# Path alignment to context rows, normalisation, projection and a top-two expert layer

A Trainium2 kernel in raw Bass, and a series of changes to it. Each change is traced through the code, then its result is given.

The kernel aligns 100 rows of each of 8 batches with 361 context rows, adds the aligned context, normalises and projects it, and sends every row through two of eight experts. Routing gives each token copy a place in one of `NT` = 20 tiles of `ST` = 128 slots; the tensor engine multiplies a slot match by per-copy marks in `bank[0]`, which yields each slot's token number and weight. The pool engine gathers rows of `normed` into the two halves of `row_in` and scatters `scaled` into `out` with an accumulating DMA. The tensor engine runs the expert products, the scalar engine the activations, and the vector engine the elementwise work and the final scaling. Engines are ordered by counted semaphores such as `s_index`, `s_in_t`, `s_down`, `s_o` and `s_added`, and dependent vector instructions by `link` on `s_v`.

## The inputs

The reference program's inputs, by name, type and shape:

~~~text
x: float32 [8, 100, 256]
ctx_1024: float32 [8, 361, 256]
L0_ffn_ln1_g: float32 [256]
L0_ffn_ln1_b: float32 [256]
L0_ffn_attn_w: float32 [256, 256]
L0_ffn_ln2_g: float32 [256]
L0_ffn_ln2_b: float32 [256]
L0_ffn_gate_w: float32 [8, 256]
L0_ffn_gate_proj: float32 [8, 1024, 256]
L0_ffn_up_proj: float32 [8, 1024, 256]
L0_ffn_down_proj: float32 [8, 256, 1024]
~~~

## The kernel

This version passes the check below. Parts that the changes do not touch are left out, as marked.

~~~python
from contextlib import ExitStack
import concourse.bass as bass
from concourse import mybir
F32 = mybir.dt.float32
BF16 = mybir.dt.bfloat16
U32 = mybir.dt.uint32
I32 = mybir.dt.int32
ALU = mybir.AluOpType
ACT = mybir.ActivationFunctionType
AX_X = mybir.AxisListType.X
NB = 8
J = 100
NI = 361
H = 256
HC = H // 128
F = 1024
FC = F // 128
NE = 8
BR = 25
KB = 16
NK = -(-NI // BR)
CB = 4
CR = CB * BR
NC = -(-NI // CR)
ROWS = [min(CR, NI - c * CR) for c in range(NC)]
BLOCKS = [min(CB, NK - c * CB) for c in range(NC)]
W = J + NK - 1
END_K, END_R = (NI - 1) // BR, (NI - 1) % BR
G = 4
PG = NB // 2
LAG = [0, 1, 2, 3, 4]
BIG = 1e30
EPS = 1e-5
RING = 3
TOP = 2
ST = 128
NT = (TOP * NB * J + NE * (ST - 1)) // ST
MT = -(-NB * J // ST)
EW = 3 * HC * F
def align_and_route(nc, x, ctx_t, ctx_n, ln, attn_t, gate_t, gate_proj, up_proj, down_proj, out):
    with ExitStack() as stack:
        def sb(name, shape, dt=F32):
            return stack.enter_context(nc.sbuf_tensor(name, shape, dt))
        def sem(name):
            return stack.enter_context(nc.semaphore(name))
        bank = [stack.enter_context(nc.psum_tensor(f"bank{i}", [128, 512], F32)) for i in range(8)]
        rows_out = nc.dram_tensor("distance_rows", (NK * BR, NB, J), F32, kind="Internal").ap()
        rows_back = nc.dram_tensor("path_rows", (NK * BR, NB, J), F32, kind="Internal").ap()
        normed = nc.dram_tensor("normed_rows", (NB * J, H), F32, kind="Internal").ap()
# ... lines 50 to 78 left out
        topf = sb("topf", [128, NB, 2])
        tops = sb("tops", [128, NB, 2])
        iota_e = sb("iota_e", [128, NE])
        picked = sb("picked", [128, TOP, NB, NE])
        chosen = sb("chosen", [128, NB, NE], BF16)
        before = sb("before", [128, ST], BF16)
        ones = sb("ones", [128, 128], BF16)
        count = sb("count", [128, NE])
# ... lines 87 to 90 left out
        ends = sb("ends", [128, NE])
        base = sb("base", [128, NE])
        place = sb("place", [128, NB, NE])
        hit = sb("hit", [128, TOP, NB, NE])
        placef = sb("placef", [128, TOP, NB])
        slot = sb("slot", [128, TOP, NB], U32)
        inner = sb("inner", [128, TOP, NB])
        outer = sb("outer", [128, TOP, NB])
        tile_no = sb("tile_no", [128, NT])
        passed = sb("passed", [128, NT, NE])
        tile_e = sb("tile_e", [128, NT])
        wrap = sb("wrap", [128, 2, NT])
        tile_w = sb("tile_w", [128, NT])
        table = sb("table", [1, 2, NT], I32)
        ends_i = sb("ends_i", [1, NE], I32)
        row_no = sb("row_no", [128, ST])
        tile_first = sb("tile_first", [128, NT])
        batch_at = sb("batch_at", [128, NB])
        row_at = sb("row_at", [128, 1])
        w_rest = sb("w_rest", [128, NB, TOP])
        w_part = sb("w_part", [128, 3, NB, TOP], BF16)
        part = sb("part", [128, 5, NT])
        behind = sb("behind", [128, 1])
        slot_w = sb("slot_w", [128, NT])
        slot_t = sb("slot_t", [128, NT])
        empty = sb("empty", [128, NT])
        fetch = sb("fetch", [128, NT], U32)
        target = sb("target", [128, NT], U32)
        flat = cost[:, :, :].rearrange("p s r -> p (s r)")
        act_g = flat[:, 0:1024].rearrange("p (q f) -> p q f", q=2)
        hid = flat[:, 1024:2048].rearrange("p (q f) -> p q f", q=2)
        row_in = flat[:, 2048:2560].rearrange("p (q h) -> p q h", q=2)
        flat = big[:, :, :].rearrange("p r w -> p (r w)")
        hidT = flat[:, 0:1024].rearrange("p (q f s) -> p q f s", q=2, f=4)
        tT = flat[:, 1024:1536].rearrange("p (q c s) -> p q c s", q=2, c=HC)
        scaled = flat[:, 1536:2048].rearrange("p (q h) -> p q h", q=2)
        ctxT = [shared[:, HC * NB * c * CR:HC * NB * (c * CR + ROWS[c])].rearrange("p (k b r) -> p k b r", k=HC, b=NB)
                for c in range(NC)]
        sq = cost[:, :, :].rearrange("p s r -> p (s r)")[:, 2048:2048 + H]
        xsq = cost[:, :, :].rearrange("p s r -> p (s r)")[:, BR + 1:BR + 1 + HC * NB * J].rearrange(
            "p (c b j) -> p c b j", c=HC, b=NB)
        bb = xn[0:CR, :, :].rearrange("p b h -> p (b h)")[:, 0:NB * J].rearrange("p (h n) -> p h n", h=2)
        half = shared[:, :].bitcast(BF16)
        NA = W * (BR + 1) * 2
        ups = half[:, 0:NA].rearrange("p (s r t) -> p s r t", s=W, t=2)
        goes = half[:, NA:2 * NA].rearrange("p (s r t) -> p s r t", s=W, t=2)
        spare = ctxn[:, :, :, :].rearrange("p c b h -> p (c b h)")
        zs = spare[:, 0:NB * H].rearrange("p (b h) -> p b h", b=NB)
        hs = spare[:, NB * H:2 * NB * H].rearrange("p (b h) -> p b h", b=NB)
        n = TOP * NB
        match = half[:, 0:n * ST].rearrange("p (n s) -> p n s", n=n)
        marks = half[:, n * ST:n * (ST + 5 * NT)].rearrange("p (n k t) -> p n k t", n=n, k=5)
        in_tile = half[:, n * (ST + 5 * NT):n * (ST + 6 * NT)].rearrange("p (n t) -> p n t", n=n)
        wflat = weights[:, :, :].rearrange("p r n -> p (r n)")
        s_x = sem("x_loaded")
        s_ct = [sem(f"ctx_t_loaded{c}") for c in range(NC)]
        s_cn = [sem(f"ctx_n_loaded{c}") for c in range(NC)]
        s_small = sem("small_loaded")
        s_w = [sem(f"expert_loaded{i}") for i in range(RING)]
        s_pool = sem("constants_ready")
        s_v = sem("vector_step")
        s_var = sem("variances_ready")
        s_std = sem("std_ready")
        s_norm = sem("normed_ready")
        s_tr = sem("transposed")
# ... lines 156 to 171 left out
        s_dev = [sem(f"deviations{n}") for n in range(3)]
        s_scale = [None, sem("scales1"), sem("scales2")]
        s_y = sem("second_norm")
        s_z = sem("third_norm")
# ... lines 176 to 184 left out
        s_dif = sem("gate_difference")
        s_sig = sem("gate_weights")
        s_gu = sem("gate_up_ready")
        s_silu = sem("silu_ready")
# ... lines 189 to 207 left out
        POOL_FIRST = 4
        POOL_EARLY = 7
        POOL_ALL = POOL_EARLY + 15
        COPIES = [(76, W), (44, 76), (12, 44), (8, 12), (4, 8), (0, 4)]
        D_BANK = [4, 5, 6, 7, 2, 3]
        @block.sync
        def _(sp):
            sp.dma_start(xs[0:J, :, :], x).then_inc(s_x, 16)
            for c in range(NC):
                n, o = ROWS[c], HC * NB * c * CR
                sp.dma_start(shared[:, o:o + HC * NB * n], ctx_t[:, o:o + HC * NB * n]).then_inc(s_ct[c], 16)
                sp.dma_start(ctxn[0:n, c, :, :], ctx_n[c * CR:c * CR + n, :, :]).then_inc(s_cn[c], 16)
            sp.dma_start(attn_w[:, :, :], attn_t).then_inc(s_small, 16)
# ... lines 221 to 229 left out
            def load_expert(e):
                r = weights[:, e % RING, :]
                n = HC * F
                sp.dma_start(r[:, 0:n], gate_proj[e]).then_inc(s_w[e % RING], 16)
                sp.dma_start(r[:, n:2 * n], up_proj[e]).then_inc(s_w[e % RING], 16)
                sp.dma_start(r[:, 2 * n:3 * n], down_proj[e]).then_inc(s_w[e % RING], 16)
            for e in range(RING):
                load_expert(e)
            def stage_path(c):
                sp.wait_ge(s_prow[c], 16 * BLOCKS[c])
                nr = BLOCKS[c] * BR
                sp.dma_start(stage[0:nr, c, :, :], rows_back[c * CR:c * CR + nr, :, :]).then_inc(s_unskew[c], 16)
# ... lines 242 to 254 left out
            sp.wait_ge(s_sum, PG)
            sp.dma_start(out[0:NB * J, :].rearrange("(b j) h -> j b h", b=NB), xs[0:J, :, :]).then_inc(s_init, 16)
            sp.wait_ge(s_table, 1)
            for e in range(RING, NE):
# ... lines 259 to 264 left out
        def _(pool):
# ... lines 266 to 268 left out
            pool.affine_select(out=ident[:, :], in_=ident[:, :], compare_op=ALU.not_equal, fill=1.0,
                               base=0, pattern=[[-1, 128]], channel_multiplier=1).then_inc(s_pool, 1)
            pool.memset(quarter[:, :], 0.25).then_inc(s_pool, 1)
            pool.memset(stage[:, NC - 1, :, :], 0.0).then_inc(s_pool, 1)
            pool.memset(big[:, :, :], BIG).then_inc(s_pool, 1)
            pool.memset(cost[:, 0, :], BIG).then_inc(s_pool, 1)
            pool.iota(iota_e[:, :], pattern=[[1, NE]], base=0, channel_multiplier=0,
                      allow_small_or_imprecise_dtypes=True).then_inc(s_pool, 1)
            pool.iota(steps[:, :], pattern=[[ST, MT]], base=0, channel_multiplier=0,
                      allow_small_or_imprecise_dtypes=True).then_inc(s_pool, 1)
            pool.iota(tile_no[:, :], pattern=[[1, NT]], base=0, channel_multiplier=0,
                      allow_small_or_imprecise_dtypes=True).then_inc(s_pool, 1)
            pool.memset(zero8[:, :], 0.0).then_inc(s_pool, 1)
            pool.memset(ones[:, :], 1.0).then_inc(s_pool, 1)
            pool.memset(before[:, :], 1.0).then_inc(s_pool, 1)
            pool.iota(row_no[:, :], pattern=[[1, ST]], base=0, channel_multiplier=0,
                      allow_small_or_imprecise_dtypes=True).then_inc(s_pool, 1)
            pool.iota(tile_first[:, :], pattern=[[ST, NT]], base=0, channel_multiplier=0,
                      allow_small_or_imprecise_dtypes=True).then_inc(s_pool, 1)
            pool.iota(batch_at[:, :], pattern=[[J, NB]], base=0, channel_multiplier=0,
                      allow_small_or_imprecise_dtypes=True).then_inc(s_pool, 1)
            pool.iota(row_at[:, :], pattern=[[0, 1]], base=1, channel_multiplier=1,
                      allow_small_or_imprecise_dtypes=True).then_inc(s_pool, 1)
            pool.iota(behind[:, :], pattern=[[0, 1]], base=NB * J + 1, channel_multiplier=1,
                      allow_small_or_imprecise_dtypes=True).then_inc(s_pool, 1)
            pool.wait_ge(s_pool, POOL_EARLY + 11)
            pool.affine_select(out=before[:, :], in_=before[:, :], compare_op=ALU.is_gt, fill=0.0,
                               base=0, pattern=[[1, ST]], channel_multiplier=-1).then_inc(s_pool, 1)
            pool.wait_ge(s_dot, 2 * NC)
            pool.memset(ups[:, :, :, 1], 1.0).then_inc(s_pool, 1)
            pool.memset(ups[:, W - 1, 0, 0:1], 0.0).then_inc(s_pool, 1)
            pool.memset(goes[:, W - 1, 0, 0:1], 0.0).then_inc(s_pool, 1)
            for g in range(PG):
                pool.wait_ge(s_h, g + 1)
                pool.tensor_tensor(xs[0:J, 2 * g:2 * g + 2, :], xs[0:J, 2 * g:2 * g + 2, :],
                                   hs[0:J, 2 * g:2 * g + 2, :], ALU.add).then_inc(s_sum, 1)
            def fetch_rows(t):
                if t >= 2:
                    pool.wait_ge(s_in_t, t - 1)
                pool.indirect_dma_start(row_in[:, t % 2, :], None, normed[:, :],
                                        bass.IndirectOffsetOnAxis(ap=fetch[:, t:t + 1], axis=0)
                                        ).then_inc(s_row[t % 2], 16)
            pool.wait_ge(s_saved, 16)
            pool.wait_ge(s_index, 1)
            for t in range(4):
                fetch_rows(t)
                if t == 1:
                    pool.wait_ge(s_init, 16)
            for t in range(NT):
                if t + 4 < NT:
                    fetch_rows(t + 4)
                pool.wait_ge(s_o, t + 1)
                if t:
                    pool.wait_ge(s_added, 16 * t)
                pool.indirect_dma_start(out[:, :], bass.IndirectOffsetOnAxis(ap=target[:, t:t + 1], axis=0),
                                        scaled[:, t % 2, :], None, compute_op=ALU.add).then_inc(s_added, 16)
            pool.wait_ge(s_added, 16 * NT)
        @block.scalar
        def _(act):
            act.wait_ge(s_var, 1)
            act.wait_ge(s_pool, POOL_FIRST)
            nc.scalar.activation(std[0:J, 0, :], mv[0:J, 0, :, 1], ACT.Sqrt, bias=eps[0:J, :]).then_inc(s_std, 1)
            for h in range(2):
                for c in range(HC):
                    act.wait_ge(s_tr, HC * h + c + 1)
                    nc.scalar.activation(xT[:, c, G * h:G * h + G, :],
                                         bank[2 * c + h][:, 0:G * J].rearrange("p (b j) -> p b j", b=G),
                                         ACT.Copy, scale=-2.0).then_inc(s_trc, 1)
            def row_norms(c):
                act.wait_ge(s_cn[c], 16)
                for b in range(NB):
                    if c + b:
                        act.wait_ge(s_aa, c * NB + b)
                    nc.scalar.activation(sq[0:ROWS[c], :], ctxn[0:ROWS[c], c, b, :], ACT.Square,
                                         accum_out=aa[0:ROWS[c], c, b:b + 1]).then_inc(s_aa, 1)
# ... lines 344 to 361 left out
            def deviation(n, g):
                act.wait_ge(s_mv[n], g + 1)
                nc.scalar.activation(std[0:J, n, 2 * g:2 * g + 2], mv[0:J, n, 2 * g:2 * g + 2, 1],
                                     ACT.Sqrt, bias=eps[0:J, :]).then_inc(s_dev[n], 1)
            def norm(n, g, src, ready):
                act.wait_ge(s_scale[n], g + 1)
                for b in (2 * g, 2 * g + 1):
                    last = nc.scalar.activation(zs[0:J, b, :], src[0:J, b, :], ACT.Identity,
                                                scale=rstd[0:J, n, b:b + 1], bias=shift[0:J, n, b:b + 1])
                last.then_inc(ready, 1)
            def copy_turned(g, first_bank, gain, turned, copied):
                act.wait_ge(turned, g + 1)
                for c in range(HC):
                    last = nc.scalar.activation(xT[:, c, 2 * g:2 * g + 2, :],
                                                bank[first_bank + g % 2][:, 2 * c * J:2 * (c + 1) * J].rearrange(
                                                    "p (b j) -> p b j", b=2),
                                                ACT.Identity, scale=ln_w[:, gain, c:c + 1],
                                                bias=ln_w[:, gain + 1, c:c + 1])
                last.then_inc(copied, 1)
# ... lines 381 to 401 left out
            act.wait_ge(s_dif, 1)
            nc.scalar.activation(tops[0:J, :, :], tops[0:J, :, :], ACT.Sigmoid).then_inc(s_sig, 1)
            def silu(n, q):
                act.wait_ge(s_gu, n + 1)
                if not isinstance(n, int) or n >= 2:
                    act.wait_ge(s_hid, n - 1)
                nc.scalar.activation(act_g[:, q, :], bank[q][:, :], ACT.Silu).then_inc(s_silu, 1)
            def copy_hidden(n, q):
                act.wait_ge(s_ht, n + 1)
                if not isinstance(n, int) or n >= 2:
                    act.wait_ge(s_down, n)
                nc.scalar.activation(hidT[:, q, :, :], bank[4 + q][:, :].rearrange("p (f j) -> p f j", f=4),
                                     ACT.Copy).then_inc(s_htc, 1)
            def tile(t, p):
                silu(2 * t + 1, 1)
                copy_hidden(2 * t, 0)
                silu(2 * t + 2, 0)
                copy_hidden(2 * t + 1, 1)
# ... lines 420 to 428 left out
        def _(dve):
            done = [0]
            def link(ins):
                done[0] += 1
                ins.then_inc(s_v, 1)
                dve.wait_ge(s_v, done[0])
# ... lines 435 to 444 left out
            for b in range(NB):
                nc.vector.tensor_scalar(xn[0:J, b, :], xs[0:J, b, :], mv[0:J, 0, b, 0:1], rstd[0:J, 0, b:b + 1],
                                        ALU.subtract, ALU.mult).then_inc(s_norm, 1)
            for h in range(2):
                for c in range(HC):
                    dve.wait_ge(s_trc, HC * h + c + 1)
                    v = xT[:, c, G * h:G * h + G, :]
                    nc.vector.tensor_tensor(xsq[:, c, G * h:G * h + G, :], v, v, ALU.mult).then_inc(s_xsq, 1)
            dve.wait_ge(s_pool, POOL_EARLY)
            for n in range(2 * NC):
# ... lines 455 to 466 left out
                v = stage[0:ROWS[c], c, G * h:G * h + G, :]
                nc.vector.tensor_scalar(v, v, 0.0, None, ALU.max).then_inc(s_sqd, 1)
            dve.wait_ge(s_pool, POOL_EARLY)
            nc.vector.memset(seed[:, :], 0.0)
# ... lines 471 to 502 left out
            for s in reversed(range(W)):
                if s < W - 1:
# ... lines 505 to 507 left out
                    nc.vector.tensor_tensor(step0.rearrange("p (r t) -> p r t", t=2), pair,
                                            goes[:, s + 1, 0:BR, :], ALU.mult).then_inc(s_v, 1)
                    done[0] += 2
                    dve.wait_ge(s_v, done[0])
                nc.vector.tensor_tensor_scan(trail[:, s, 1:2 * BR + 1],
                                             ups[:, s, 0:BR, :].rearrange("p r t -> p (r t)"), step0,
                                             trail[:, s, 0:1], ALU.mult, ALU.add).then_inc(s_back, 1)
                dve.wait_ge(s_back, W - s)
            def two(a, g):
                return a[0:J, 2 * g:2 * g + 2, :]
            def pair(i):
                return bank[i][0:J, :].rearrange("p (b h) -> p b h", b=2)
            for turn in range(PG + 4):
                g0, g1, g2, g3, g4 = (turn - n for n in LAG)
                if g0 < PG:
                    dve.wait_ge(s_exp, g0 + 1)
                    nc.vector.tensor_tensor(two(xs, g0), two(xs, g0), pair(4 + g0), ALU.add).then_inc(s_x2, 1)
                for n, g in ((0, g1), (1, g2), (2, g4)):
                    if 0 <= g < PG:
# ... lines 527 to 530 left out
                for n, g in ((1, g2), (2, g4)):
                    if 0 <= g < PG:
                        dve.wait_ge(s_mv[n], g + 1)
                        nc.vector.scalar_tensor_tensor(shift[0:J, n, 2 * g:2 * g + 2], mv[0:J, n, 2 * g:2 * g + 2, 0], -1.0,
                                                       rstd[0:J, n, 2 * g:2 * g + 2], ALU.mult, ALU.mult
                                                       ).then_inc(s_scale[n], 1)
                if 0 <= g1 < PG:
                    dve.wait_ge(s_mv[0], g1 + 1)
                    for b in (2 * g1, 2 * g1 + 1):
                        nc.vector.tensor_scalar(xn[0:J, b, :], xs[0:J, b, :], mv[0:J, 0, b, 0:1], rstd[0:J, 0, b:b + 1],
                                                ALU.subtract, ALU.mult).then_inc(s_y, 1)
                if g0 < PG:
                    dve.wait_ge(s_x2, g0 + 1)
                    for b in (2 * g0, 2 * g0 + 1):
                        last = nc.vector.bn_stats(out=bn6[0:J, 0, b, :], in_=xs[0:J, b, :])
                if 0 <= g3 < PG:
                    dve.wait_ge(s_att, g3 + 1)
                    dve.wait_ge(s_exp, PG)
                    nc.vector.tensor_tensor(two(hs, g3), two(xn, g3), pair(4 + g3 % 2), ALU.add).then_inc(s_h, 1)
                if 0 <= g1 < PG:
                    dve.wait_ge(s_y, 2 * g1 + 2)
# ... lines 552 to 564 left out
            dve.wait_ge(s_log, PG)
            link(nc.vector.tensor_copy(logit[0:J, :, :], bank[6][0:J, 0:NB * NE].rearrange("p (b e) -> p b e", b=NB)))
            for b in range(NB):
                last = nc.vector.max(out=top[0:J, b, :], in_=logit[0:J, b, :])
            link(last)
            for b in range(NB):
                nc.vector.max_index(out=topi[0:J, b, :], in_max=top[0:J, b, :], in_values=logit[0:J, b, :])
            nc.vector.tensor_tensor(tops[0:J, :, 0], top[0:J, :, 0], top[0:J, :, 1], ALU.subtract)
            nc.vector.tensor_tensor(tops[0:J, :, 1], top[0:J, :, 1], top[0:J, :, 0], ALU.subtract).then_inc(s_dif, 1)
            dve.wait_ge(s_dif, 1)
            link(nc.vector.tensor_copy(topf[0:J, :, :], topi[0:J, :, 0:2]))
            for k in range(TOP):
                last = nc.vector.tensor_tensor(picked[0:J, k, :, :], iota_e[0:J, :].unsqueeze(1).to_broadcast([J, NB, NE]),
                                               topf[0:J, :, k:k + 1].to_broadcast([J, NB, NE]), ALU.is_equal)
            link(last)
            nc.vector.tensor_tensor(chosen[0:J, :, :], picked[0:J, 0, :, :], picked[0:J, 1, :, :],
                                    ALU.add).then_inc(s_pick, 1)
            dve.wait_ge(s_sig, 1)
            link(nc.vector.tensor_copy(w_part[0:J, 0, :, :], tops[0:J, :, :]))
            link(nc.vector.tensor_tensor(w_rest[0:J, :, :], tops[0:J, :, :], w_part[0:J, 0, :, :], ALU.subtract))
            link(nc.vector.tensor_copy(w_part[0:J, 1, :, :], w_rest[0:J, :, :]))
            nc.vector.tensor_tensor(w_part[0:J, 2, :, :], w_rest[0:J, :, :], w_part[0:J, 1, :, :], ALU.subtract)
            dve.wait_ge(s_rank, 1)
            link(nc.vector.tensor_copy(count[:, :], bank[7][:, NB * NE:NB * NE + NE]))
            link(nc.vector.tensor_tensor(more[:, :, :], count[:, :].unsqueeze(2).to_broadcast([128, NE, MT]),
                                         steps[:, :].unsqueeze(1).to_broadcast([128, NE, MT]), ALU.is_gt))
            link(nc.vector.tensor_reduce(tiles[:, :], more[:, :, :], AX_X, ALU.add))
            link(nc.vector.tensor_tensor_scan(ends[:, :], tiles[:, :], zero8[:, :], 0.0, ALU.add, ALU.add))
            link(nc.vector.tensor_tensor(base[:, :], ends[:, :], tiles[:, :], ALU.subtract))
            link(nc.vector.tensor_scalar(base[:, :], base[:, :], float(ST), None, ALU.mult))
            link(nc.vector.tensor_tensor(place[0:J, :, :], bank[7][0:J, 0:NB * NE].rearrange("p (b e) -> p b e", b=NB),
                                         base[0:J, :].unsqueeze(1).to_broadcast([J, NB, NE]), ALU.add))
            for k in range(TOP):
                last = nc.vector.tensor_tensor(hit[0:J, k, :, :], picked[0:J, k, :, :], place[0:J, :, :], ALU.mult)
            link(last)
            link(nc.vector.tensor_reduce(placef[0:J, :, :], hit[0:J, :, :, :], AX_X, ALU.add))
            link(nc.vector.tensor_copy(slot[0:J, :, :], placef[0:J, :, :]))
            link(nc.vector.tensor_scalar(slot[0:J, :, :], slot[0:J, :, :], ST - 1, None, ALU.bitwise_and))
            link(nc.vector.tensor_copy(inner[0:J, :, :], slot[0:J, :, :]))
            link(nc.vector.tensor_tensor(outer[0:J, :, :], placef[0:J, :, :], inner[0:J, :, :], ALU.subtract))
            n = TOP * NB
            outer_b = outer[0:J, :, :].rearrange("p k b -> p (k b)").unsqueeze(2).to_broadcast([J, n, NT])
            link(nc.vector.tensor_tensor(in_tile[0:J, :, :], outer_b,
                                         tile_first[0:J, :].unsqueeze(1).to_broadcast([J, n, NT]), ALU.is_equal))
            for k in range(TOP):
                o = slice(k * NB, (k + 1) * NB)
                nc.vector.tensor_tensor(marks[0:J, o, 0, :], in_tile[0:J, o, :],
                                        batch_at[0:J, :].unsqueeze(2).to_broadcast([J, NB, NT]), ALU.mult)
                for m in range(3):
                    nc.vector.tensor_tensor(marks[0:J, o, 2 + m, :], in_tile[0:J, o, :],
                                            w_part[0:J, m, :, k:k + 1].to_broadcast([J, NB, NT]), ALU.mult)
            nc.vector.tensor_scalar(marks[0:J, :, 1, :], in_tile[0:J, :, :], row_at[0:J, :], None, ALU.mult)
            for q in range(0, n, 4):
                nc.vector.tensor_tensor(match[0:J, q:q + 4, :],
                                        inner[0:J, :, :].rearrange("p k b -> p (k b)")[:, q:q + 4].unsqueeze(2).to_broadcast([J, 4, ST]),
                                        row_no[0:J, :].unsqueeze(1).to_broadcast([J, 4, ST]),
                                        ALU.is_equal).then_inc(s_match, 1)
            link(nc.vector.tensor_tensor(passed[:, :, :], ends[:, :].unsqueeze(1).to_broadcast([128, NT, NE]),
                                         tile_no[:, :].unsqueeze(2).to_broadcast([128, NT, NE]), ALU.is_le))
            link(nc.vector.tensor_reduce(tile_e[:, :], passed[:, :, :], AX_X, ALU.add))
            link(nc.vector.tensor_scalar(tile_e[:, :], tile_e[:, :], float(NE - 1), None, ALU.min))
            nc.vector.tensor_scalar(wrap[:, 0, :], tile_e[:, :], float(RING), -float(RING), ALU.is_ge, ALU.mult)
            link(nc.vector.tensor_scalar(wrap[:, 1, :], tile_e[:, :], float(2 * RING), -float(RING), ALU.is_ge, ALU.mult))
            link(nc.vector.tensor_tensor(wrap[:, 0, :], wrap[:, 0, :], wrap[:, 1, :], ALU.add))
            link(nc.vector.tensor_tensor(tile_w[:, :], wrap[:, 0, :], tile_e[:, :], ALU.add))
            nc.vector.tensor_scalar(table[:, 1, :], tile_w[0:1, :], float(EW), None, ALU.mult)
            nc.vector.tensor_copy(table[:, 0, :], tile_e[0:1, :])
            nc.vector.tensor_copy(ends_i[:, :], ends[0:1, :]).then_inc(s_table, 1)
            dve.wait_ge(s_marks, 1)
            link(nc.vector.tensor_copy(part[:, :, :], bank[0][:, 0:5 * NT].rearrange("p (k t) -> p k t", k=5)))
            link(nc.vector.tensor_tensor(slot_t[:, :], part[:, 0, :], part[:, 1, :], ALU.add))
            nc.vector.tensor_scalar(fetch[:, :], slot_t[:, :], 1.0, 0.0, ALU.subtract, ALU.max)
            link(nc.vector.tensor_scalar(empty[:, :], slot_t[:, :], 0.0, behind[:, :], ALU.is_equal, ALU.mult))
            nc.vector.scalar_tensor_tensor(target[:, :], empty[:, :], 1.0, slot_t[:, :],
                                           ALU.subtract, ALU.add).then_inc(s_index, 1)
            link(nc.vector.tensor_tensor(slot_w[:, :], part[:, 2, :], part[:, 3, :], ALU.add))
            link(nc.vector.tensor_tensor(slot_w[:, :], slot_w[:, :], part[:, 4, :], ALU.add))
            def inputs(t, p):
                dve.wait_ge(s_in_t, t + 1)
                if not isinstance(t, int) or t >= 2:
                    dve.wait_ge(s_gu, 2 * t - 2)
                for c in range(HC):
                    last = nc.vector.tensor_scalar(tT[:, p, c, :], bank[7][:, c * ST:(c + 1) * ST],
                                                   ln_w[:, 2, c:c + 1], ln_w[:, 3, c:c + 1], ALU.mult, ALU.add)
                last.then_inc(s_in, 1)
            def hidden(n, q):
                dve.wait_ge(s_silu, n + 1)
                if not isinstance(n, int) or n >= 2:
                    dve.wait_ge(s_ht, n - 1)
                nc.vector.tensor_tensor(hid[:, q, :], act_g[:, q, :], bank[2 + q][:, :], ALU.mult).then_inc(s_hid, 1)
            def scale(t, p):
                dve.wait_ge(s_down, 2 * t + 3)
                if not isinstance(t, int) or t >= 2:
                    dve.wait_ge(s_added, 16 * (t - 1))
                nc.vector.tensor_scalar(scaled[:, p, :], bank[6][:, 0:H], slot_w[:, bass.ds(t, 1)], None,
                                        ALU.mult).then_inc(s_o, 1)
            inputs(0, 0)
            hidden(0, 0)
# ... lines 663 to 665 left out
            def tile(t, p):
                inputs(t + 1, 1 - p)
                hidden(2 * t + 1, 1)
                scale(t - 1, 1 - p)
                hidden(2 * t + 2, 0)
# ... lines 671 to 677 left out
            scale(NT - 1, 1)
        @block.tensor
        def _(pe):
            pe.wait_ge(s_pool, POOL_FIRST)
            for h in range(2):
                for c in range(HC):
                    for b in range(G * h, G * h + G):
                        pe.wait_ge(s_norm, b + 1)
                        last = nc.tensor.transpose(bank[2 * c + h][:, (b % G) * J:(b % G + 1) * J],
                                                   xn[0:J, b, c * 128:(c + 1) * 128], ident[0:J, 0:J])
                    last.then_inc(s_tr, 1)
# ... lines 689 to 708 left out
            for c in reversed(range(NC)):
                pe.wait_ge(s_unskew[c], 16)
                for b in range(NB):
                    last = nc.tensor.matmul(bank[4 + b // 2][0:J, b % 2 * H:(b % 2 + 1) * H], stage[0:ROWS[c], c, b, :], ctxn[0:ROWS[c], c, b, :],
                                            start=(c == NC - 1 and b % 2 == 0), stop=(c == 0 and b % 2 == 1))
                    if c == 0 and b % 2:
                        last.then_inc(s_exp, 1)
            def turn_pair(g, first_bank, ready, turned, copied):
                pe.wait_ge(ready, g + 1)
                if g >= 2:
                    pe.wait_ge(copied, g - 1)
                for c in range(HC):
                    for b in range(2):
                        o = (2 * c + b) * J
                        last = nc.tensor.transpose(bank[first_bank + g % 2][:, o:o + J],
                                                   zs[0:J, 2 * g + b, c * 128:(c + 1) * 128], ident[0:J, 0:J])
                last.then_inc(turned, 1)
            pe.wait_ge(s_small, 48)
            for turn in range(2, PG + 4):
# ... lines 728 to 732 left out
                if g2 < PG:
# ... lines 734 to 737 left out
                    for b in range(2):
                        for c in range(HC):
                            last = nc.tensor.matmul(bank[4 + g2 % 2][0:J, b * H:(b + 1) * H], xT[:, c, 2 * g2 + b, :],
                                                    attn_w[:, c, :], start=(c == 0), stop=(c == HC - 1))
                    last.then_inc(s_att, 1)
                if 0 <= g3:
# ... lines 744 to 746 left out
                    for b in (2 * g3, 2 * g3 + 1):
                        for c in range(HC):
                            last = nc.tensor.matmul(bank[6][0:J, b * NE:(b + 1) * NE], xT[:, c, b, :], gate_w[:, c, :],
                                                    start=(c == 0), stop=(c == HC - 1))
                    last.then_inc(s_log, 1)
            pe.wait_ge(s_pick, 1)
            chosen_f = chosen[0:J, :, :].rearrange("p b e -> p (b e)")
            nc.tensor.matmul(bank[7][0:J, 0:NB * NE], before[0:J, 0:J], chosen_f, start=True, stop=False)
            for d in range(1, NB):
                nc.tensor.matmul(bank[7][0:J, d * NE:NB * NE], ones[0:J, 0:J], chosen_f[:, 0:(NB - d) * NE],
                                 start=False, stop=(d == NB - 1))
            for b in range(NB):
                last = nc.tensor.matmul(bank[7][:, NB * NE:NB * NE + NE], ones[0:J, :], chosen_f[:, b * NE:(b + 1) * NE],
                                        start=(b == 0), stop=(b == NB - 1))
            last.then_inc(s_rank, 1)
            n = TOP * NB
            for i in range(n):
                pe.wait_ge(s_match, i // 4 + 1)
                last = nc.tensor.matmul(bank[0][:, 0:5 * NT], match[0:J, i, :],
                                        marks[0:J, i, :, :].rearrange("p k t -> p (k t)"),
                                        start=(i == 0), stop=(i == n - 1))
            last.then_inc(s_marks, 1)
            pe.wait_ge(s_index, 1)
            pe.wait_ge(s_table, 1)
            pe.sem_inc(s_down, 1)
            def expert(t):
                return pe.value_load(table[0:1, 0, bass.ds(t, 1)], min_val=0, max_val=NE - 1)
            def place_of(t):
                return pe.value_load(table[0:1, 1, bass.ds(t, 1)], min_val=0, max_val=(RING - 1) * EW)
            def turn_in(t, p, loads):
                pe.wait_ge(s_row[p], 16 * loads)
                if not isinstance(t, int) or t >= 1:
                    pe.wait_ge(s_in, t)
                for c in range(HC):
                    last = nc.tensor.transpose(bank[7][:, c * ST:(c + 1) * ST],
                                               row_in[:, p, c * 128:(c + 1) * 128],
                                               ident[:, :])
                last.then_inc(s_in_t, 1)
            def gate_up(n, q, p, at):
                if not isinstance(n, int) or n >= 2:
                    pe.wait_ge(s_hid, n - 1)
                for k in range(2):
                    for c in range(HC):
                        nc_o = (k * HC + c) * F + q * 512
                        last = nc.tensor.matmul(bank[2 * k + q][:, :], tT[:, p, c, :], wflat[:, bass.ds(at + nc_o, 512)],
                                                start=(c == 0), stop=(c == HC - 1))
                last.then_inc(s_gu, 1)
            def first_half(t, p):
                e, at = expert(t), place_of(t)
                pe.wait_ge(s_ready, e + 1)
                pe.wait_ge(s_in, t + 1)
                gate_up(2 * t, 0, p, at)
            def turn_hidden(n, q):
                pe.wait_ge(s_hid, n + 1)
                if not isinstance(n, int) or n >= 2:
                    pe.wait_ge(s_htc, n - 1)
                for f in range(4):
                    last = nc.tensor.transpose(bank[4 + q][:, f * ST:(f + 1) * ST], hid[:, q, f * 128:(f + 1) * 128],
                                               ident[:, :])
                last.then_inc(s_ht, 1)
            def down(n, q, t, p, at):
                pe.wait_ge(s_htc, n + 1)
                if q == 0 and (not isinstance(t, int) or t >= 1):
                    pe.wait_ge(s_o, t)
                for f in range(4):
                    o = 2 * HC * F + (4 * q + f) * H
                    last = nc.tensor.matmul(bank[6][:, 0:H], hidT[:, q, f, :],
                                            wflat[:, bass.ds(at + o, H)], start=(q == 0 and f == 0), stop=(q == 1 and f == 3))
                last.then_inc(s_down, 1)
            def tile(t, p, loads):
                here = place_of(t)
                gate_up(2 * t + 1, 1, p, here)
                if not isinstance(t, int) or t < NT - 1:
                    turn_in(t + 1, 1 - p, loads)
                turn_hidden(2 * t, 0)
                if not isinstance(t, int) or t:
                    down(2 * t - 1, 1, t - 1, 1 - p, place_of(t - 1))
                if not isinstance(t, int) or t < NT - 1:
                    first_half(t + 1, 1 - p)
                turn_hidden(2 * t + 1, 1)
                down(2 * t, 0, t, p, here)
# ... lines 828 to 835 left out
def kernel(x, ctx_1024, L0_ffn_ln1_g, L0_ffn_ln1_b, L0_ffn_attn_w, L0_ffn_ln2_g, L0_ffn_ln2_b,
# ... lines 837 to 840 left out
    def by_partition(a, axis):
        a = np.moveaxis(np.asarray(a), axis, 0)
        return np.moveaxis(a.reshape((a.shape[0] // 128, 128) + a.shape[1:]), 0, 1)
# ... lines 844 to 858 left out
    for name, a in laid.items():
        arrays[name] = np.ascontiguousarray(a)
        args.append(nc.dram_tensor(name, a.shape, mybir.dt.from_np(a.dtype), kind="ExternalInput").ap())
    args.append(nc.dram_tensor("out", (NB * J + ST, H), F32, kind="ExternalOutput").ap())
# ... lines 863 to 866 left out
~~~

## The check

Each version is built for the chip and then run in the instruction-level simulator with its race detector on. The run must end, and the outputs must be finite and agree with the reference within bounds. A version can fail by a data race (a PSUM bank conflict among them), a semaphore race, a deadlock, NaN or inf, wrong values, a read of memory that it has not written, or a refusal by the build. The simulator fills memory that was never written with NaN and refuses most reads of bytes that still belong to an earlier tile.

## Change 1, to the kernel above

~~~diff
--- before.py
+++ after.py
@@ -105,11 +105,7 @@
         ends_i = sb("ends_i", [1, NE], I32)
         row_no = sb("row_no", [128, ST])
         tile_first = sb("tile_first", [128, NT])
-        batch_at = sb("batch_at", [128, NB])
-        row_at = sb("row_at", [128, 1])
-        w_rest = sb("w_rest", [128, NB, TOP])
-        w_part = sb("w_part", [128, 3, NB, TOP], BF16)
-        part = sb("part", [128, 5, NT])
+        token_1 = sb("token_1", [128, TOP, NB])
         behind = sb("behind", [128, 1])
         slot_w = sb("slot_w", [128, NT])
         slot_t = sb("slot_t", [128, NT])
@@ -138,9 +134,9 @@
         zs = spare[:, 0:NB * H].rearrange("p (b h) -> p b h", b=NB)
         hs = spare[:, NB * H:2 * NB * H].rearrange("p (b h) -> p b h", b=NB)
         n = TOP * NB
-        match = half[:, 0:n * ST].rearrange("p (n s) -> p n s", n=n)
-        marks = half[:, n * ST:n * (ST + 5 * NT)].rearrange("p (n k t) -> p n k t", n=n, k=5)
-        in_tile = half[:, n * (ST + 5 * NT):n * (ST + 6 * NT)].rearrange("p (n t) -> p n t", n=n)
+        match = shared[:, 0:n * ST].rearrange("p (n s) -> p n s", n=n)
+        in_tile = shared[:, n * (ST + 2 * NT):n * (ST + 3 * NT)].rearrange("p (n t) -> p n t", n=n)
+        marks = shared[:, n * ST:n * (ST + 2 * NT)].rearrange("p (n k t) -> p n k t", n=n, k=2)
         wflat = weights[:, :, :].rearrange("p r n -> p (r n)")
         s_x = sem("x_loaded")
         s_ct = [sem(f"ctx_t_loaded{c}") for c in range(NC)]
@@ -285,10 +281,9 @@
                       allow_small_or_imprecise_dtypes=True).then_inc(s_pool, 1)
             pool.iota(tile_first[:, :], pattern=[[ST, NT]], base=0, channel_multiplier=0,
                       allow_small_or_imprecise_dtypes=True).then_inc(s_pool, 1)
-            pool.iota(batch_at[:, :], pattern=[[J, NB]], base=0, channel_multiplier=0,
-                      allow_small_or_imprecise_dtypes=True).then_inc(s_pool, 1)
-            pool.iota(row_at[:, :], pattern=[[0, 1]], base=1, channel_multiplier=1,
-                      allow_small_or_imprecise_dtypes=True).then_inc(s_pool, 1)
+            for k in range(TOP):
+                pool.iota(token_1[:, k, :], pattern=[[J, NB]], base=1, channel_multiplier=1,
+                          allow_small_or_imprecise_dtypes=True).then_inc(s_pool, 1)
             pool.iota(behind[:, :], pattern=[[0, 1]], base=NB * J + 1, channel_multiplier=1,
                       allow_small_or_imprecise_dtypes=True).then_inc(s_pool, 1)
             pool.wait_ge(s_pool, POOL_EARLY + 11)
@@ -579,11 +574,6 @@
             link(last)
             nc.vector.tensor_tensor(chosen[0:J, :, :], picked[0:J, 0, :, :], picked[0:J, 1, :, :],
                                     ALU.add).then_inc(s_pick, 1)
-            dve.wait_ge(s_sig, 1)
-            link(nc.vector.tensor_copy(w_part[0:J, 0, :, :], tops[0:J, :, :]))
-            link(nc.vector.tensor_tensor(w_rest[0:J, :, :], tops[0:J, :, :], w_part[0:J, 0, :, :], ALU.subtract))
-            link(nc.vector.tensor_copy(w_part[0:J, 1, :, :], w_rest[0:J, :, :]))
-            nc.vector.tensor_tensor(w_part[0:J, 2, :, :], w_rest[0:J, :, :], w_part[0:J, 1, :, :], ALU.subtract)
             dve.wait_ge(s_rank, 1)
             link(nc.vector.tensor_copy(count[:, :], bank[7][:, NB * NE:NB * NE + NE]))
             link(nc.vector.tensor_tensor(more[:, :, :], count[:, :].unsqueeze(2).to_broadcast([128, NE, MT]),
@@ -606,14 +596,14 @@
             outer_b = outer[0:J, :, :].rearrange("p k b -> p (k b)").unsqueeze(2).to_broadcast([J, n, NT])
             link(nc.vector.tensor_tensor(in_tile[0:J, :, :], outer_b,
                                          tile_first[0:J, :].unsqueeze(1).to_broadcast([J, n, NT]), ALU.is_equal))
+            nc.vector.tensor_tensor(marks[0:J, :, 0, :], in_tile[0:J, :, :],
+                                    token_1[0:J, :, :].rearrange("p k b -> p (k b)").unsqueeze(2).to_broadcast([J, n, NT]),
+                                    ALU.mult)
+            dve.wait_ge(s_sig, 1)
             for k in range(TOP):
                 o = slice(k * NB, (k + 1) * NB)
-                nc.vector.tensor_tensor(marks[0:J, o, 0, :], in_tile[0:J, o, :],
-                                        batch_at[0:J, :].unsqueeze(2).to_broadcast([J, NB, NT]), ALU.mult)
-                for m in range(3):
-                    nc.vector.tensor_tensor(marks[0:J, o, 2 + m, :], in_tile[0:J, o, :],
-                                            w_part[0:J, m, :, k:k + 1].to_broadcast([J, NB, NT]), ALU.mult)
-            nc.vector.tensor_scalar(marks[0:J, :, 1, :], in_tile[0:J, :, :], row_at[0:J, :], None, ALU.mult)
+                nc.vector.tensor_tensor(marks[0:J, o, 1, :], in_tile[0:J, o, :],
+                                        tops[0:J, :, k:k + 1].to_broadcast([J, NB, NT]), ALU.mult)
             for q in range(0, n, 4):
                 nc.vector.tensor_tensor(match[0:J, q:q + 4, :],
                                         inner[0:J, :, :].rearrange("p k b -> p (k b)")[:, q:q + 4].unsqueeze(2).to_broadcast([J, 4, ST]),
@@ -631,14 +621,12 @@
             nc.vector.tensor_copy(table[:, 0, :], tile_e[0:1, :])
             nc.vector.tensor_copy(ends_i[:, :], ends[0:1, :]).then_inc(s_table, 1)
             dve.wait_ge(s_marks, 1)
-            link(nc.vector.tensor_copy(part[:, :, :], bank[0][:, 0:5 * NT].rearrange("p (k t) -> p k t", k=5)))
-            link(nc.vector.tensor_tensor(slot_t[:, :], part[:, 0, :], part[:, 1, :], ALU.add))
+            nc.vector.tensor_copy(slot_t[:, :], bank[0][:, 0:NT])
+            link(nc.vector.tensor_copy(slot_w[:, :], bank[0][:, NT:2 * NT]))
             nc.vector.tensor_scalar(fetch[:, :], slot_t[:, :], 1.0, 0.0, ALU.subtract, ALU.max)
             link(nc.vector.tensor_scalar(empty[:, :], slot_t[:, :], 0.0, behind[:, :], ALU.is_equal, ALU.mult))
             nc.vector.scalar_tensor_tensor(target[:, :], empty[:, :], 1.0, slot_t[:, :],
                                            ALU.subtract, ALU.add).then_inc(s_index, 1)
-            link(nc.vector.tensor_tensor(slot_w[:, :], part[:, 2, :], part[:, 3, :], ALU.add))
-            link(nc.vector.tensor_tensor(slot_w[:, :], slot_w[:, :], part[:, 4, :], ALU.add))
             def inputs(t, p):
                 dve.wait_ge(s_in_t, t + 1)
                 if not isinstance(t, int) or t >= 2:
@@ -762,7 +750,7 @@
             n = TOP * NB
             for i in range(n):
                 pe.wait_ge(s_match, i // 4 + 1)
-                last = nc.tensor.matmul(bank[0][:, 0:5 * NT], match[0:J, i, :],
+                last = nc.tensor.matmul(bank[0][:, 0:2 * NT], match[0:J, i, :],
                                         marks[0:J, i, :, :].rearrange("p k t -> p (k t)"),
                                         start=(i == 0), stop=(i == n - 1))
             last.then_inc(s_marks, 1)
~~~

The change replaces the split BF16 marks with two FP32 columns per token copy, a token number from `token_1` and the weight from `tops`, and copies `slot_t` and `slot_w` straight from `bank[0]`. Two things are to be checked: whether the FP32 `match`, `marks` and `in_tile` views fit in `shared` without overlap, and whether the `s_pool` thresholds still match the increments made.

`ctxT` already reaches column 2 × 8 × 361 = 5776 of `shared`. With n = 16, `ST` = 128 and `NT` = 20, `match` takes FP32 columns 0 to 2047, `marks` 2048 to 2687 and `in_tile` 2688 to 3007, so the views are disjoint and inside the buffer. They cover `ups` and the first 88 elements of `goes`; the backward scan reads those on the same engine and ends with `dve.wait_ge(s_back, W - s)` at s = 0.

Two iotas leave, `batch_at` and `row_at`. The loop over `TOP` = 2 puts two into the same position, each with one `s_pool` increment, so `POOL_EARLY + 11` and `POOL_ALL` count as many instructions as they did.

`token_1` is 1 + partition + 100·b, the sum of the two removed columns, in the (k, b) order of `match`. The matmul writes 40 columns, which the copies read as `0:NT` and `NT:2 * NT`. Both copies stand ahead of `s_index`, which the tensor engine awaits before `gate_up` reuses `bank[0]`, and `s_sig` is awaited before `tops` is read.

Verdict: it passes the check.

Result: the version passed the check.

## Change 2, on top of change 1

~~~diff
--- before.py
+++ after.py
@@ -305,13 +305,12 @@
                                         ).then_inc(s_row[t % 2], 16)
             pool.wait_ge(s_saved, 16)
             pool.wait_ge(s_index, 1)
-            for t in range(4):
-                fetch_rows(t)
-                if t == 1:
-                    pool.wait_ge(s_init, 16)
+            fetch_rows(0)
+            fetch_rows(1)
+            pool.wait_ge(s_init, 16)
             for t in range(NT):
-                if t + 4 < NT:
-                    fetch_rows(t + 4)
+                if t + 2 < NT:
+                    fetch_rows(t + 2)
                 pool.wait_ge(s_o, t + 1)
                 if t:
                     pool.wait_ge(s_added, 16 * t)
~~~

The change shortens the lead of `fetch_rows` over the scatter loop from four tiles to two. Two things are to be checked: whether every tile that must be fetched before `scale(t)` can raise `s_o` is issued ahead of the wait for `t + 1`, and whether each half of `row_in` has been read by `turn_in` before its next fetch.

`scale(t)` waits for `s_down` at 2t + 3, so it needs the second `down` of tile t. For t below 18 the tensor engine issues that one inside `tile(t + 1)`, behind the `turn_in` of tile t + 2, which waits on `s_row` for row tile t + 2. Raising `s_o` to t + 1 thus needs gathers 0 to t + 2. The pool issues 0 and 1 before the loop and t + 2 in step t, ahead of `pool.wait_ge(s_o, t + 1)`, so exactly enough are out. At t = 18 and 19 no tile t + 2 exists, and `turn_in` is guarded by `t < NT - 1`.

`fetch_rows(t)` for t ≥ 2 waits for `s_in_t` at t - 1, and `turn_in` raises it once, on its last transpose. That count means `turn_in` of tile t - 2, the previous reader of half `t % 2`, has finished.

The wait is also reachable. Gather 2 needs only tile 0 turned. In a later step t, the pool has already passed `s_o` at t, whose `down` follows `turn_in` of tile t + 1; the Trainium skill's TensorE page says matmuls complete in program order.

Verdict: it passes the check.

Result: the version passed the check.

## Change 3, to the kernel above

~~~diff
--- before.py
+++ after.py
@@ -310,13 +310,12 @@
                                         ).then_inc(s_row[t % 2], 16)
             pool.wait_ge(s_saved, 16)
             pool.wait_ge(s_index, 1)
-            for t in range(4):
-                fetch_rows(t)
-                if t == 1:
-                    pool.wait_ge(s_init, 16)
+            fetch_rows(0)
+            fetch_rows(1)
+            pool.wait_ge(s_init, 16)
             for t in range(NT):
-                if t + 4 < NT:
-                    fetch_rows(t + 4)
+                if t + 2 < NT:
+                    fetch_rows(t + 2)
                 pool.wait_ge(s_o, t + 1)
                 if t:
                     pool.wait_ge(s_added, 16 * t)
~~~

The change issues two gathers before the scatter loop instead of four, and inside the loop calls `fetch_rows(t + 2)` instead of `fetch_rows(t + 4)`. Two things are to be checked: whether the `s_in_t` wait keeps a gather off a `row_in` half still being transposed, and whether no `s_o` wait on the pool queue depends on a gather queued behind it.

Gather t writes `row_in[:, t % 2, :]`, the half that gather t - 2 filled. For t ≥ 2 it first waits for `s_in_t` at t - 1. `turn_in` increments that semaphore on the last of its two transposes, so t - 1 means tiles 0 to t - 2 are turned and the half is free. `turn_in` itself waited on `s_row[p]`, so one gather per half is in flight on each semaphore.

In step t the pool waits for `s_o` at t + 1, raised by `scale(t)` after `s_down` reaches 2t + 3. For t below 18 the last `down` of tile t is in the tensor engine's `tile(t + 1)`, and the furthest row tile ahead of it is the one that `turn_in(t + 1, 1 - p, loads)` takes there, tile t + 2. `fetch_rows(t + 2)` precedes the wait, so gathers 0 to t + 2 are all issued, and the next, t + 3, is not needed; from t = 18 on, all 20 gathers are out.

The remaining waits close too. In a step t from 1 on, the pool has already passed `s_o` at t, whose `down` follows `turn_in` of tile t + 1, so the `s_in_t` wait of gather t + 2 is already met. `scale(t)` needs `s_added` at 16(t - 1), from scatters of earlier steps, and `s_init` is still passed after gather 1 and before the first scatter.

Verdict: it passes the check.

Result: the version passed the check.
